# A change to a kernel

A Trainium2 kernel in Tile for eight cores. Each change is traced through the code before it is run; then its result is given, and at the end why.

## The inputs

From the reference program:

~~~python
kernel_name = 'mk_seq_postln_d1_jaxref_r4_8d1ddb'
~~~

The reference program's inputs, by name, type and shape, before any split over the cores:

~~~text
L0_attn_x: bfloat16 [4, 1024, 512]
L0_attn_Wq: bfloat16 [512, 1024]
L0_attn_Wk: bfloat16 [512, 256]
L0_attn_Wv: bfloat16 [512, 256]
L0_attn_Wo: bfloat16 [1024, 512]
L0_attn_lambda_q1: bfloat16 [32]
L0_attn_lambda_k1: bfloat16 [32]
L0_attn_lambda_q2: bfloat16 [32]
L0_attn_lambda_k2: bfloat16 [32]
L0_attn_gn_w: bfloat16 [1024]
L0_attn_gn_b: bfloat16 [1024]
L0_ffn_W_up: bfloat16 [2048, 512]
L0_ffn_W_gate: bfloat16 [2048, 512]
L0_ffn_W_down: bfloat16 [512, 2048]
~~~

## The kernel

This version passes the check below.

~~~python
import math
import ml_dtypes
import numpy as np
import concourse.bass as bass
import concourse.tile as tile
from concourse import mybir
BF = mybir.dt.bfloat16
F32 = mybir.dt.float32
I32 = mybir.dt.int32
ACT = mybir.ActivationFunctionType
ALU = mybir.AluOpType
AX = mybir.AxisListType
ENG = mybir.EngineType
GROUP = [list(range(8))]
T = 1024
SCALE = 1.0 / math.sqrt(32.0)
RL_LO = 1e-30
RL_HI = 1e20
def input_shard_spec():
    j = ("core_b", "hbm")
    r = ("core_a", "core_b", "hbm")
    return {
        "L0_attn_Wq": (None, j),
        "L0_attn_Wk": (None, j),
        "L0_attn_Wv": (None, j),
        "L0_attn_gn_w": (j,),
        "L0_attn_gn_b": (j,),
        "L0_ffn_W_up": (r, None),
        "L0_ffn_W_gate": (r, None),
        "L0_ffn_W_down": (None, r),
    }
def _tables():
    d = np.arange(128) % 32
    inv = 1.0 / 10000.0 ** ((d // 2) * 2 / 32.0)
    ang = inv[:, None] * np.arange(T)[None, :]
    cossin = np.concatenate([np.cos(ang), np.sin(ang)], axis=1)
    rot = np.zeros((128, 128), np.float32)
    for p in range(0, 128, 2):
        rot[p + 1, p] = -1.0
        rot[p, p + 1] = 1.0
    ident = np.eye(128, dtype=np.float32)
    blk = np.kron(np.eye(2), np.ones((64, 64))).astype(np.float32) / 64.0
    bf = ml_dtypes.bfloat16
    return cossin.astype(bf), np.concatenate([rot, ident], axis=1).astype(bf), blk
def kernel(tc, ins, outs):
    nc = tc.nc
    x = ins["L0_attn_x"]
    out = outs[0]
    cossin_np, rotid_np, blk_np = _tables()
    cs_d = nc.inline_tensor(cossin_np, name="cs_tab")
    ri_d = nc.inline_tensor(rotid_np, name="ri_tab")
    bo_d = nc.inline_tensor(blk_np, name="bo_tab")
    with (
        tc.tile_pool(name="const", bufs=1) as cp,
        tc.tile_pool(name="big", bufs=5) as bp,
        tc.tile_pool(name="work", bufs=2) as wp,
        tc.tile_pool(name="psS", bufs=3, space=bass.MemoryType.PSUM) as psS,
        tc.tile_pool(name="psM", bufs=2, space=bass.MemoryType.PSUM) as psM,
        tc.manual_schedule(engines={ENG.PE, ENG.Activation, ENG.Pool, ENG.DVE}),
    ):
        pid = nc.sync.partition_id()
        xt = [bp.tile([128, 8, 512], BF, tag="big", name=f"x{b}") for b in range(2)]
        xsrc = [x[bass.ds((pid // 4) * 2 + b, 1), :, :].rearrange("o (n p) d -> p (o n) d", p=128) for b in range(2)]
        cs_src = cs_d[:, :].rearrange("p (c t) -> p c t", c=2)
        rotid = cp.tile([128, 256], BF, name="rotid")
        rot = rotid[:, 0:128]
        ident = rotid[:, 128:256]
        wk1 = cp.tile([128, 4, 64], BF, name="wk1")
        wq = cp.tile([128, 4, 256], BF, name="wq")
        wv = cp.tile([128, 4, 64], BF, name="wv")
        cs = cp.tile([128, 2, T], BF, name="cs")
        wnat = bp.tile([128, 4, 1024], BF, tag="big", name="wnat")
        wu_n = wnat[:, 0, :].rearrange("p (n d) -> p n d", n=2)
        wg_n = wnat[:, 1, :].rearrange("p (n d) -> p n d", n=2)
        wd_n = wnat[:, 2, :].rearrange("p (n d) -> p n d", n=4)
        lam4 = cp.tile([128, 4, 32], BF, name="lam4")
        gnwb = cp.tile([128, 2, 2], BF, name="gnwb")
        bones = cp.tile([128, 128], F32, name="bones")
        wo = cp.tile([128, 8, 512], BF, name="wo")
        xres = cp.tile([128, 4, 512], BF, name="xres")
        nc.scalar.dma_start(out=rotid[:], in_=ri_d[:, :])
        nc.scalar.dma_start(out=wk1[:], in_=ins["L0_attn_Wk"][:, :].rearrange("(k p) f -> p k f", p=128))
        nc.scalar.dma_start(out=wq[:], in_=ins["L0_attn_Wq"][:, :].rearrange("(k p) f -> p k f", p=128))
        def load_x(b, n0):
            for n in range(n0, n0 + 4, 2):
                nc.sync.dma_start(out=xt[b][:, n : n + 2, :], in_=xsrc[b][:, n : n + 2, :])
        load_x(0, 0)
        nc.sync.dma_start(out=cs[:, :, 0:512], in_=cs_src[:, :, 0:512])
        nc.sync.dma_start(out=wv[:], in_=ins["L0_attn_Wv"][:, :].rearrange("(k p) f -> p k f", p=128))
        load_x(0, 4)
        nc.sync.dma_start(out=cs[:, :, 512:T], in_=cs_src[:, :, 512:T])
        for n, k in enumerate(("q1", "k1", "q2", "k2")):
            nc.sync.dma_start(out=lam4[:, n, :], in_=ins["L0_attn_lambda_" + k][None, :].to_broadcast([128, 32]))
        nc.sync.dma_start(out=wu_n, in_=ins["L0_ffn_W_up"][:, :].rearrange("(n p) d -> p n d", p=128))
        nc.sync.dma_start(out=wg_n, in_=ins["L0_ffn_W_gate"][:, :].rearrange("(n p) d -> p n d", p=128))
        nc.sync.dma_start(out=wd_n, in_=ins["L0_ffn_W_down"][:, :].rearrange("(n p) e -> p n e", p=128))
        load_x(1, 0)
        load_x(1, 4)
        nc.sync.dma_start(out=gnwb[:, 0, :], in_=ins["L0_attn_gn_w"][:].rearrange("(b p) -> p b", p=128))
        nc.sync.dma_start(out=gnwb[:, 1, :], in_=ins["L0_attn_gn_b"][:].rearrange("(b p) -> p b", p=128))
        nc.sync.dma_start(out=bones[:], in_=bo_d[:, :])
        nc.sync.dma_start(out=wo[:], in_=ins["L0_attn_Wo"][:, :].rearrange("(k p) d -> p k d", p=128))
        nc.sync.dma_start(out=xres[:], in_=x[:, bass.ds(pid * 128, 128), :].rearrange("b p d -> p b d"))
        warm = cp.tile([128, 512], BF, name="warm")
        nc.vector.memset(warm[:], 0.0)
        neghalf = cp.tile([128, 2], F32, name="neghalf")
        nc.gpsimd.memset(neghalf[:], -0.5)
        onesf = cp.tile([128, 128], F32, name="onesf")
        nc.gpsimd.memset(onesf[:], 1.0 / (2048 * 512))
        one1 = cp.tile([128, 1], F32, name="one1")
        nc.gpsimd.memset(one1[:], 1.0)
        vaug = []
        for b in range(2):
            va = cp.tile([128, 8, 65], BF, name=f"va{b}")
            nc.gpsimd.memset(va[:, :, 64:65], 1.0)
            vaug.append(va)
        wk = cp.tile([128, 4, 2, 64], BF, name="wk")
        for c in range(2):
            nc.vector.tensor_copy(out=wk[:, :, c, :], in_=wk1[:])
        pwarm = psS.tile([128, 2, 512], F32, tag="S", name="pwarm")
        for n in range(10):
            nc.tensor.matmul(pwarm[:, n % 2, :], lhsT=warm[:, 0:128], rhs=warm[:], start=True, stop=True)
        qk = [cp.tile([128, 3, T], BF, name=f"qr{b}") for b in range(2)]
        class Project:
            def __init__(self, b):
                self.b = b
                self.xT = bp.tile([128, 4, T], BF, tag="big", name=f"xT{b}")
                self.state = {}
            def xpose(self, n, act=False):
                b = self.b
                pt = psM.tile([128, 4, 128], BF, tag="m", name=f"pt{b}_{n}")
                for k in range(4):
                    nc.tensor.transpose(pt[:, k, :], xt[b][:, n, k * 128 : (k + 1) * 128], ident)
                dst = self.xT[:, :, n * 128 : (n + 1) * 128]
                if act:
                    nc.scalar.copy(out=dst, in_=pt[:])
                else:
                    nc.vector.tensor_copy(out=dst, in_=pt[:])
            def proj(self, h, blk, dense=False):
                b = self.b
                if dense:
                    pp = psS.tile([128, 2, 512], F32, tag="S", name=f"pp{b}{h}{blk}")
                    dst, rdst = pp[:, 0, :], pp[:, 1, :]
                else:
                    pp = psM.tile([128, 512], F32, tag="m", name=f"pp{b}{h}{blk}")
                    dst, rdst = pp[:], None
                for k in range(4):
                    w = wk[:, k, :, :] if blk == 2 else wq[:, k, blk * 128 : (blk + 1) * 128]
                    nc.tensor.matmul(dst, lhsT=w, rhs=self.xT[:, k, h * 512 : (h + 1) * 512], start=(k == 0), stop=(k == 3))
                qs = wp.tile([128, 512], BF, tag="qs", bufs=3, name=f"qs{b}{h}{blk}")
                if dense:
                    nc.scalar.copy(out=qs[:], in_=dst)
                else:
                    nc.vector.tensor_copy(out=qs[:], in_=dst)
                t1 = wp.tile([128, 512], BF, tag="t1", name=f"t1{b}{h}{blk}")
                eng = nc.vector if b == 0 else nc.gpsimd
                eng.tensor_tensor(out=t1[:], in0=qs[:], in1=cs[:, 0, h * 512 : h * 512 + 512], op=ALU.mult)
                self.state[h, blk] = (qs, t1, rdst)
            def rope(self, h, blk):
                b, qr = self.b, qk[self.b]
                qs, t1, pr = self.state.pop((h, blk))
                if pr is None:
                    prt = psM.tile([128, 512], F32, tag="m", name=f"pr{b}{h}{blk}")
                    pr = prt[:]
                nc.tensor.matmul(pr, lhsT=rot, rhs=qs[:], start=True, stop=True)
                t2 = wp.tile([128, 512], BF, tag="t2", name=f"t2{b}{h}{blk}")
                nc.vector.tensor_tensor(out=t2[:], in0=pr, in1=cs[:, 1, h * 512 : h * 512 + 512], op=ALU.mult)
                nc.vector.tensor_tensor(out=qr[:, blk, h * 512 : (h + 1) * 512], in0=t1[:], in1=t2[:], op=ALU.add)
            def vproj(self, h):
                b = self.b
                pv = psM.tile([128, 4, 64], F32, tag="m", name=f"pv{b}{h}")
                for n in range(4):
                    for k in range(4):
                        nc.tensor.matmul(pv[:, n, :], lhsT=self.xT[:, k, (4 * h + n) * 128 : (4 * h + n + 1) * 128], rhs=wv[:, k, :], start=(n == 0 and k == 0), stop=(k == 3), skip_group_check=True)
                nc.vector.tensor_copy(out=vaug[b][:, 4 * h : 4 * h + 4, 0:64], in_=pv[:])
            def half_dense(self, h):
                for n in range(4):
                    self.xpose(4 * h + n, act=n % 2 == 1)
                self.proj(h, 2, True)
                self.proj(h, 0, True)
                self.rope(h, 2)
                self.proj(h, 1, True)
                self.rope(h, 0)
                self.vproj(h)
                self.rope(h, 1)
            def half_units(self, h):
                u = [lambda n=n: self.xpose(4 * h + n) for n in range(4)]
                u.append(lambda: self.proj(h, 2))
                u.append(lambda: self.vproj(h))
                u.append(lambda: self.rope(h, 2))
                u.append(lambda: self.proj(h, 0))
                u.append(lambda: self.rope(h, 0))
                u.append(lambda: self.proj(h, 1))
                u.append(lambda: self.rope(h, 1))
                return u
        W = {}
        W["part"] = cp.tile([128, 3], F32, name="wpart")
        def ternary_abs(n):
            nc.scalar.activation(out=wnat[:, 3, :], in_=wnat[:, n, :], func=ACT.Abs, accum_out=W["part"][:, n : n + 1])
        def ternary_gather():
            allp = cp.tile([128, 8, 3], F32, name="allp")
            with tc.collective(replica_groups=GROUP, shared_outs=[allp[:]], sems=1) as cc:
                (s0,) = cc.sems
                inc = cc.remote_dma_broadcast_einops(allp[:], W["part"][:], remote_sem=s0, repeat="R p f -> S p R f")
                cc.wait_inc(s0, inc, acquire=[allp[:]])
            W["allp"] = allp
        def ternary_scale():
            tot = cp.tile([128, 3], F32, name="wtot")
            nc.vector.tensor_reduce(out=tot[:], in_=W["allp"][:].rearrange("p r f -> p f r"), axis=AX.X, op=ALU.add)
            pw = psM.tile([128, 512], F32, tag="m", name="pw")
            nc.tensor.matmul(pw[:, 0:3], lhsT=onesf[:], rhs=tot[:], start=True, stop=True)
            sc = cp.tile([128, 3], F32, name="wsc")
            nc.vector.tensor_scalar(out=sc[:], in0=pw[:, 0:3], scalar1=1e-8, scalar2=None, op0=ALU.add)
            th = cp.tile([128, 2, 3], F32, name="wth")
            nc.vector.tensor_scalar(out=th[:, 0, :], in0=sc[:], scalar1=0.5, scalar2=None, op0=ALU.mult)
            nc.vector.tensor_scalar(out=th[:, 1, :], in0=sc[:], scalar1=-0.5, scalar2=None, op0=ALU.mult)
            ssum = cp.tile([128, 1], F32, name="ssum")
            nc.vector.tensor_tensor(out=ssum[:], in0=sc[:, 1:2], in1=sc[:, 2:3], op=ALU.mult)
            nc.vector.tensor_tensor(out=ssum[:], in0=ssum[:], in1=th[:, 0, 0:1], op=ALU.mult)
            W["th"], W["ssum"] = th, ssum
            W["wsend"] = bp.tile([128, 3072], BF, tag="big", name="wsend")
        def ternary_quant(n, half):
            sl = slice(half * 512, half * 512 + 512)
            w, c, th = wnat[:, n, sl], wnat[:, 3, sl], W["th"]
            nc.vector.tensor_scalar(out=c, in0=w, scalar1=th[:, 1, n : n + 1], scalar2=None, op0=ALU.is_lt)
            nc.vector.scalar_tensor_tensor(out=w, in0=w, scalar=th[:, 0, n : n + 1], in1=c, op0=ALU.is_gt, op1=ALU.subtract)
        def ternary_pose(n, half):
            tq = wnat[:, n, :]
            na, nb = (2, 4) if n < 2 else (4, 2)
            ws = W["wsend"][:, n * 1024 : (n + 1) * 1024].rearrange("p (k a c) -> p a k c", k=nb, a=na)
            ni = na // 2
            pt = psM.tile([128, ni, nb, 128], BF, tag="m", name=f"wtp{n}{half}")
            for i in range(ni):
                for k in range(nb):
                    s = ((half * ni + i) * nb + k) * 128
                    nc.tensor.transpose(pt[:, i, k, :], tq[:, s : s + 128], ident)
            nc.vector.tensor_copy(out=ws[:, half * ni : (half + 1) * ni, :, :], in_=pt[:])
        def ternary_send():
            wall = cp.tile([128, 8, 3072], BF, name="wall")
            with tc.collective(replica_groups=GROUP, shared_outs=[wall[:]], sems=1) as cc:
                (s0,) = cc.sems
                inc = cc.remote_dma_broadcast_einops(wall[:], W["wsend"][:], remote_sem=s0, repeat="R p f -> S p R f")
                cc.wait_inc(s0, inc, acquire=[wall[:]])
            W["wall"] = wall
        OTs = [bp.tile([128, 2, T], BF, tag="OT", bufs=2, name=f"OT{b}") for b in range(2)]
        bst = [cp.tile([128, 2, 2, 6], F32, name=f"bst{b}") for b in range(2)]
        rls = [cp.tile([128, 16, 4], F32, name=f"rl{b}") for b in range(2)]
        Os = {}
        seen = [set(), set()]
        steps = []
        for b in range(2):
            for i in (range(8), (4, 5, 6, 7, 3, 2, 1, 0))[b]:
                for blk in range(2):
                    for j0 in range(0, i + 1, 4):
                        steps.append((b, i, blk, j0, min(4, i + 1 - j0)))
        NS = len(steps)
        Stile, etile, accs = {}, {}, {}
        def scores(u):
            b, i, blk, j0, n = steps[u]
            qr = qk[b]
            S = [psS.tile([128, 2, 512], F32, tag="S", name=f"S{u}_{p}") for p in range(2)]
            for jj in range(n):
                j = j0 + jj
                for rg in range(4):
                    ps = slice(rg * 32, rg * 32 + 32)
                    nc.tensor.matmul(
                        S[rg // 2][:, rg % 2, jj * 128 : (jj + 1) * 128],
                        lhsT=qr[ps, 2, j * 128 : (j + 1) * 128],
                        rhs=qr[ps, blk, i * 128 : (i + 1) * 128],
                        start=True, stop=True, skip_group_check=True,
                    )
            Stile[u] = S
        def exps(u, p):
            b, i, blk, j0, n = steps[u]
            e = wp.tile([128, 2, 512], BF, tag="e", bufs=6, name=f"e{u}_{p}")
            nc.scalar.activation(out=e[:, :, 0 : n * 128], in_=Stile[u][p][:, :, 0 : n * 128], func=ACT.Exp, scale=SCALE)
            if j0 + n == i + 1:
                dg = e[:, :, (n - 1) * 128 : n * 128]
                nc.gpsimd.affine_select(out=dg, in_=dg, pattern=[[0, 2], [1, 128]], compare_op=ALU.is_ge, fill=0.0, base=0, channel_multiplier=-1)
            etile[u, p] = e
        def av(u, p):
            b, i, blk, j0, n = steps[u]
            if j0 == 0 and p == 0:
                accs[b, i, blk] = psM.tile([128, 4, 65], F32, tag="m", name=f"acc{b}{i}{blk}")
            acc = accs[b, i, blk]
            e = etile.pop((u, p))
            for jj in range(n):
                for m in range(2):
                    nc.tensor.matmul(
                        acc[:, 2 * p + m, :],
                        lhsT=e[:, m, jj * 128 : (jj + 1) * 128],
                        rhs=vaug[b][:, j0 + jj, :],
                        start=(j0 == 0 and jj == 0 and p == 0 and m == 0),
                        stop=(j0 + jj == i),
                        skip_group_check=True,
                    )
            if p == 1 and j0 + n == i + 1:
                finish_block(b, i, blk, acc)
        def finish_block(b, i, blk, acc):
            if blk == 0:
                Os[b, i] = wp.tile([128, 2, 128], BF, tag="O", bufs=3, name=f"O{b}{i}")
            O = Os[b, i]
            rl = rls[b][:, 2 * i + blk, :]
            nc.vector.reciprocal(out=rl, in_=acc[:, :, 64])
            nrm = wp.tile([128, 2, 2, 64], F32, tag="nrm", name=f"nrm{b}{i}{blk}")
            nc.vector.tensor_tensor(out=nrm[:].rearrange("p a m f -> p (a m) f"), in0=acc[:, :, 0:64], in1=rl[:, :, None].to_broadcast([128, 4, 64]), op=ALU.mult)
            nc.vector.scalar_tensor_tensor(
                out=O[:, blk, :].rearrange("p (a f) -> p a f", a=2),
                in0=nrm[:, :, 1, :], scalar=nlam[:, 0:1], in1=nrm[:, :, 0, :], op0=ALU.mult, op1=ALU.add,
            )
        def transpose_O(b, i):
            O, OT = Os.pop((b, i)), OTs[b]
            po = psM.tile([128, 2, 128], BF, tag="m", name=f"po{b}{i}")
            for blk in range(2):
                nc.tensor.transpose(po[:, blk, :], O[:, blk, :], ident)
            nc.vector.tensor_copy(out=OT[:, :, i * 128 : (i + 1) * 128], in_=po[:])
            seen[b].add(i)
            q = i // 4
            if all(4 * q + r in seen[b] for r in range(4)):
                for blk in range(2):
                    nc.vector.bn_stats(out=bst[b][:, blk, q, :], in_=OT[:, blk, q * 512 : (q + 1) * 512])
        def guard(b):
            ext = cp.tile([128, 2], F32, name=f"ext{b}")
            flat = rls[b][:].rearrange("p a m -> p (a m)")
            nc.vector.tensor_reduce(out=ext[:, 0:1], in_=flat, axis=AX.X, op=ALU.min)
            nc.vector.tensor_reduce(out=ext[:, 1:2], in_=flat, axis=AX.X, op=ALU.max)
            nc.vector.tensor_scalar(out=ext[:, 0:1], in0=ext[:, 0:1], scalar1=RL_LO, scalar2=None, op0=ALU.is_lt)
            bad = cp.tile([128, 1], F32, name=f"bad{b}")
            nc.vector.scalar_tensor_tensor(out=bad[:], in0=ext[:, 1:2], scalar=RL_HI, in1=ext[:, 0:1], op0=ALU.is_gt, op1=ALU.add)
            pb = psM.tile([1, 1], F32, tag="m", name=f"pb{b}")
            nc.tensor.matmul(pb[:], lhsT=bad[:], rhs=one1[:], start=True, stop=True)
            flag = cp.tile([1, 1], I32, name=f"flag{b}")
            nc.vector.tensor_copy(out=flag[:], in_=pb[:])
            rv = nc.values_load(flag[0:1, 0:1], skip_runtime_bounds_check_because="only compared with zero")
            with tc.If(rv > 0):
                exact_attention(b)
        def exact_attention(b):
            qr, va, OT = qk[b], vaug[b], OTs[b]
            qflat = qr[:].rearrange("p c t -> p (c t)")
            OTflat = OT[:].rearrange("p c t -> p (c t)")
            sx = bp.tile([128, T], F32, tag="big", name=f"xs{b}")
            xe = bp.tile([128, 2, T], BF, tag="big", name=f"xe{b}")
            msk = bp.tile([128, 2 * T], F32, tag="big", name=f"xk{b}")
            mx = wp.tile([128, 1], F32, tag="xm", bufs=1, name=f"xm{b}")
            rl = wp.tile([128, 4], F32, tag="xrl", bufs=1, name=f"xrl{b}")
            nrm = wp.tile([128, 2, 2, 64], F32, tag="xn", bufs=1, name=f"xn{b}")
            O = wp.tile([128, 128], BF, tag="xO", bufs=1, name=f"xO{b}")
            qsel = wp.tile([128, 128], BF, tag="xq", bufs=1, name=f"xq{b}")
            nc.gpsimd.memset(msk[:], 0.0)
            nc.gpsimd.affine_select(out=msk[:], in_=msk[:], pattern=[[-1, 2 * T]], compare_op=ALU.is_ge, fill=-3.0e38, base=T, channel_multiplier=1)
            with tc.For_i(0, 2) as blk:
                with tc.For_i(0, 8) as i:
                    acc = psM.tile([128, 4, 65], F32, tag="m", name=f"xacc{b}")
                    nc.vector.tensor_copy(out=qsel[:], in_=qflat[:, bass.ds(blk * T + i * 128, 128)])
                    for rg in range(4):
                        ps = slice(rg * 32, rg * 32 + 32)
                        for h in range(2):
                            Sx = psM.tile([128, 512], F32, tag="m", name=f"xS{b}{rg}{h}")
                            nc.tensor.matmul(Sx[:], lhsT=qsel[ps, :], rhs=qr[ps, 2, h * 512 : (h + 1) * 512], start=True, stop=True)
                            nc.vector.tensor_tensor(out=sx[:, h * 512 : (h + 1) * 512], in0=Sx[:], in1=msk[:, bass.ds(T - i * 128 + h * 512, 512)], op=ALU.add)
                        nc.vector.tensor_reduce(out=mx[:], in_=sx[:], axis=AX.X, op=ALU.max)
                        nc.vector.tensor_scalar(out=sx[:], in0=sx[:], scalar1=mx[:, 0:1], scalar2=None, op0=ALU.subtract)
                        nc.scalar.activation(out=xe[:, 0, :], in_=sx[:], func=ACT.Exp, scale=SCALE)
                        pt = psM.tile([128, 8, 128], BF, tag="m", name=f"xp{b}{rg}")
                        for j in range(8):
                            nc.tensor.transpose(pt[:, j, :], xe[:, 0, j * 128 : (j + 1) * 128], ident)
                        nc.vector.tensor_copy(out=xe[:, 1, :], in_=pt[:].rearrange("p a b -> p (a b)"))
                        for j in range(8):
                            nc.tensor.matmul(acc[:, rg, :], lhsT=xe[:, 1, j * 128 : (j + 1) * 128], rhs=va[:, j, :], start=(rg == 0 and j == 0), stop=(j == 7), skip_group_check=True)
                    nc.vector.reciprocal(out=rl[:], in_=acc[:, :, 64])
                    nc.vector.tensor_tensor(out=nrm[:].rearrange("p a m f -> p (a m) f"), in0=acc[:, :, 0:64], in1=rl[:, :, None].to_broadcast([128, 4, 64]), op=ALU.mult)
                    nc.vector.scalar_tensor_tensor(
                        out=O[:].rearrange("p (a f) -> p a f", a=2),
                        in0=nrm[:, :, 1, :], scalar=nlam[:, 0:1], in1=nrm[:, :, 0, :], op0=ALU.mult, op1=ALU.add,
                    )
                    po = psM.tile([128, 128], BF, tag="m", name=f"xpo{b}")
                    nc.tensor.transpose(po[:], O[:], ident)
                    nc.vector.tensor_copy(out=OTflat[:, bass.ds(blk * T + i * 128, 128)], in_=po[:])
            for q in range(2):
                for blk in range(2):
                    nc.vector.bn_stats(out=bst[b][:, blk, q, :], in_=OT[:, blk, q * 512 : (q + 1) * 512])
        def group_norm_send(b):
            OT = OTs[b]
            mv = cp.tile([128, 2, 2], F32, name=f"mv{b}")
            for blk in range(2):
                nc.vector.bn_aggr(out=mv[:, blk, :], in_=bst[b][:, blk, :, :].rearrange("p a b -> p (a b)"))
            sq = cp.tile([128, 2, 1], F32, name=f"sq{b}")
            nc.vector.tensor_tensor(out=sq[:], in0=mv[:, :, 0:1], in1=mv[:, :, 0:1], op=ALU.mult)
            nc.vector.tensor_tensor(out=mv[:, :, 1:2], in0=mv[:, :, 1:2], in1=sq[:], op=ALU.add)
            pg = psM.tile([128, 512], F32, tag="m", name=f"pg{b}")
            nc.tensor.matmul(pg[:, 0:4], lhsT=bones[:], rhs=mv[:].rearrange("p a b -> p (a b)"), start=True, stop=True)
            gs = cp.tile([128, 2, 2], F32, name=f"gs{b}")
            nc.vector.tensor_copy(out=gs[:].rearrange("p a b -> p (a b)"), in_=pg[:, 0:4])
            gv = cp.tile([128, 2], F32, name=f"gv{b}")
            nc.vector.tensor_tensor(out=gv[:], in0=gs[:, :, 0], in1=gs[:, :, 0], op=ALU.mult)
            nc.vector.tensor_tensor(out=gv[:], in0=gs[:, :, 1], in1=gv[:], op=ALU.subtract)
            nc.vector.tensor_scalar(out=gv[:], in0=gv[:], scalar1=1e-5, scalar2=None, op0=ALU.add)
            nc.gpsimd.tensor_tensor(out=gv[:], in0=gv[:], in1=neghalf[:], op=ALU.pow)
            ga = cp.tile([128, 2], F32, name=f"ga{b}")
            nc.vector.tensor_tensor(out=ga[:], in0=gv[:], in1=gn08[:, 0, :], op=ALU.mult)
            gc = cp.tile([128, 2], F32, name=f"gc{b}")
            nc.vector.tensor_tensor(out=gc[:], in0=gs[:, :, 0], in1=ga[:], op=ALU.mult)
            nc.vector.tensor_tensor(out=gc[:], in0=gn08[:, 1, :], in1=gc[:], op=ALU.subtract)
            snd = bp.tile([128, 8, 256], BF, tag="snd", bufs=2, name=f"snd{b}")
            for blk in range(2):
                nc.vector.tensor_scalar(
                    out=snd[:, :, blk * 128 : (blk + 1) * 128],
                    in0=OT[:, blk, :].rearrange("p (r t) -> p r t", r=8),
                    scalar1=ga[:, blk : blk + 1], scalar2=gc[:, blk : blk + 1], op0=ALU.mult, op1=ALU.add,
                )
            rcv = cp.tile([128, 8, 256], BF, name=f"rcv{b}")
            col = tc.collective(replica_groups=GROUP, shared_outs=[rcv[:]], sems=1)
            cc = col.__enter__()
            (s0,) = cc.sems
            inc = cc.remote_dma_broadcast_einops(rcv[:], snd[:], remote_sem=s0, rearrange="R p S f -> S p R f")
            rcvs[b] = rcv
            def arrive():
                cc.wait_inc(s0, inc, acquire=[rcv[:]])
                col.__exit__(None, None, None)
            return arrive
        rcvs = {}
        def layernorm(u, o, nm):
            st = wp.tile([128, 6], F32, tag="lnst", name=f"lnst{nm}")
            nc.vector.bn_stats(out=st[:], in_=u)
            mv = wp.tile([128, 2], F32, tag="lnmv", name=f"lnmv{nm}")
            nc.vector.bn_aggr(out=mv[:], in_=st[:])
            rs = wp.tile([128, 1], F32, tag="lnrs", name=f"lnrs{nm}")
            nc.vector.tensor_scalar(out=rs[:], in0=mv[:, 1:2], scalar1=1e-5, scalar2=None, op0=ALU.add)
            nc.gpsimd.tensor_tensor(out=rs[:], in0=rs[:], in1=neghalf[:, 0:1], op=ALU.pow)
            nc.vector.tensor_scalar(out=o, in0=u, scalar1=mv[:, 0:1], scalar2=rs[:, 0:1], op0=ALU.subtract, op1=ALU.mult)
        class Ffn:
            def __init__(self, b):
                self.b = b
                self.x1 = cp.tile([128, 2, 512], BF, name=f"x1{b}")
                self.x1T = cp.tile([128, 4, 256], BF, name=f"x1T{b}")
                self.hid = None
                self.y2 = cp.tile([128, 2, 512], BF, name=f"y2{b}")
                self.oall = {}
            def wo_half(self, g, half):
                b, rcv = self.b, rcvs[self.b]
                W["open"] = half == 0
                if half == 0:
                    self.py = psM.tile([128, 512], F32, tag="m", name=f"py{b}{g}")
                for k in range(4 * half, 4 * half + 4):
                    s, blk = g * 4 + k // 2, k % 2
                    nc.tensor.matmul(self.py[:], lhsT=rcv[:, s, blk * 128 : (blk + 1) * 128], rhs=wo[:, k, :], start=(k == 0), stop=(k == 7))
                if half == 1:
                    u = wp.tile([128, 512], F32, tag="u", name=f"u{b}{g}")
                    nc.vector.tensor_tensor(out=u[:], in0=self.py[:], in1=xres[:, 2 * g + b, :], op=ALU.add)
                    layernorm(u[:], self.x1[:, g, :], f"a{b}{g}")
            def pose(self, g):
                b = self.b
                pt = psM.tile([128, 4, 128], BF, tag="m", name=f"px{b}{g}")
                for k in range(4):
                    nc.tensor.transpose(pt[:, k, :], self.x1[:, g, k * 128 : (k + 1) * 128], ident)
                nc.vector.tensor_copy(out=self.x1T[:, :, g * 128 : (g + 1) * 128], in_=pt[:])
            def expert(self, r, eb, dense):
                b, wall, th_ = self.b, W["wall"], W["th"]
                if self.hid is None:
                    self.hid = bp.tile([128, 16, 256], BF, tag="big", name=f"hid{b}")
                nb = 2 if dense else 1
                N = nb * 256
                if dense:
                    pu = psS.tile([128, 2, 512], F32, tag="S", name=f"pu{b}{r}")
                else:
                    pu = psM.tile([128, 2, 256], F32, tag="m", name=f"pu{b}{r}{eb}")
                for w in range(2):
                    for q in range(nb):
                        for k in range(4):
                            o = w * 1024 + k * 256 + (eb + q) * 128
                            nc.tensor.matmul(
                                pu[:, w, q * 256 : (q + 1) * 256], lhsT=wall[:, r, o : o + 128], rhs=self.x1T[:, k, :],
                                start=(k == 0 and (dense or w == 0) and (q == 0)), stop=(k == 3), skip_group_check=True,
                            )
                th = wp.tile([128, 512], F32, tag="th", name=f"th{b}{r}{eb}")
                nc.scalar.activation(out=th[:, 0:N], in_=pu[:, 0, :], func=ACT.Tanh, scale=th_[:, 0, 0:1])
                ug = wp.tile([128, 512], F32, tag="ug", name=f"ug{b}{r}{eb}")
                nc.vector.scalar_tensor_tensor(out=ug[:, 0:N], in0=th[:, 0:N], scalar=1.0, in1=pu[:, 0, :], op0=ALU.add, op1=ALU.mult)
                nc.vector.tensor_tensor(out=self.hid[:, 2 * r + eb : 2 * r + eb + nb, :].rearrange("p a t -> p (a t)"), in0=ug[:, 0:N], in1=pu[:, 1, :], op=ALU.mult)
            def down(self, g, quarter):
                b, wall = self.b, W["wall"]
                if quarter == 0:
                    self.pd = psM.tile([128, 512], F32, tag="m", name=f"pd{b}{g}")
                for k in range(4 * quarter, 4 * quarter + 4):
                    nc.tensor.matmul(self.pd[:], lhsT=self.hid[:, k, g * 128 : (g + 1) * 128], rhs=wall[:, k // 2, 2048 + (k % 2) * 512 : 2048 + (k % 2) * 512 + 512], start=(k == 0), stop=(k == 15))
                if quarter == 3:
                    z = wp.tile([128, 512], F32, tag="u", name=f"z{b}{g}")
                    nc.vector.scalar_tensor_tensor(out=z[:], in0=self.pd[:], scalar=W["ssum"][:, 0:1], in1=self.x1[:, g, :], op0=ALU.mult, op1=ALU.add)
                    layernorm(z[:], self.y2[:, g, :], f"b{b}{g}")
            def gather_out(self, g):
                oall = bp.tile([128, 8, 512], BF, tag="big", name=f"oall{self.b}{g}")
                col = tc.collective(replica_groups=GROUP, shared_outs=[oall[:]], sems=1)
                cc = col.__enter__()
                (s0,) = cc.sems
                inc = cc.remote_dma_broadcast_einops(oall[:], self.y2[:, g, :], remote_sem=s0, repeat="R p f -> S p R f")
                def store():
                    cc.wait_inc(s0, inc, acquire=[oall[:]])
                    col.__exit__(None, None, None)
                    nc.sync.dma_start(out=out[2 * g + self.b, :, :].rearrange("(r p) d -> p r d", p=128), in_=oall[:])
                return store
        P0, P1 = Project(0), Project(1)
        P0.half_dense(0)
        lprod = cp.tile([128, 2, 32], F32, name="lprod")
        lsum = cp.tile([128, 2], F32, name="lsum")
        lexp = cp.tile([128, 2], F32, name="lexp")
        nlam = cp.tile([128, 1], F32, name="nlam")
        gn08 = cp.tile([128, 2, 2], F32, name="gn08")
        def lambdas():
            nc.vector.tensor_tensor(out=lprod[:], in0=lam4[:, 0:4:2, :], in1=lam4[:, 1:4:2, :], op=ALU.mult)
            nc.vector.tensor_reduce(out=lsum[:], in_=lprod[:], axis=AX.X, op=ALU.add)
            nc.scalar.activation(out=lexp[:], in_=lsum[:], func=ACT.Exp)
            nc.vector.tensor_tensor(out=nlam[:], in0=lexp[:, 1:2], in1=lexp[:, 0:1], op=ALU.subtract)
            nc.vector.tensor_scalar(out=nlam[:], in0=nlam[:], scalar1=-0.2, scalar2=None, op0=ALU.add)
        ffn0, ffn1 = Ffn(0), Ffn(1)
        fill = [(0, f) for f in P0.half_units(1)]
        body = P1.half_units(0) + P1.half_units(1)
        tern = [ternary_scale]
        for n in range(3):
            for h in range(2):
                tern.append(lambda n=n, h=h: ternary_quant(n, h))
            for h in range(2):
                tern.append(lambda n=n, h=h: ternary_pose(n, h))
        tern.append(ternary_send)
        mix = []
        bi = ti = 0
        while bi < len(body) or ti < len(tern):
            if ti * len(body) <= bi * len(tern) and ti < len(tern):
                mix.append(tern[ti])
                ti += 1
            else:
                mix.append(body[bi])
                bi += 1
        fill += [(8, f) for f in mix]
        late = []
        def pop(u):
            for q in (fill,) if W.get("open") else (late, fill):
                if q and q[0][0] <= u:
                    q.pop(0)[1]()
                    return True
            return False
        def ends_block(st):
            return st[3] + st[4] == st[1] + 1
        scores(0)
        arrive = [None, None]
        for u in range(NS):
            b, i, blk, j0, n = steps[u]
            exps(u, 0)
            exps(u, 1)
            if u == 0:
                lambdas()
            if 1 <= u <= 3:
                ternary_abs(u - 1)
            if u == 5:
                ternary_gather()
            if u == 20:
                nc.vector.tensor_scalar(out=gn08[:], in0=gnwb[:], scalar1=0.8, scalar2=None, op0=ALU.mult)
            if u + 1 < NS:
                scores(u + 1)
            if u < 24:
                pop(u)
            elif late:
                pop(u)
            if u > 0:
                av(u - 1, 1)
                pb, pi, pblk = steps[u - 1][:3]
                if pblk == 1 and ends_block(steps[u - 1]):
                    late.append((u + 1, lambda pb=pb, pi=pi: transpose_O(pb, pi)))
            if u == 26:
                assert not late and not fill
                guard(0)
                arrive[0] = group_norm_send(0)
            if u == 30:
                arrive[0]()
                fill += [(0, lambda g=g, h=h: ffn0.wo_half(g, h)) for g in range(2) for h in range(2)]
                fill += [(0, lambda: ffn0.pose(0)), (0, lambda: ffn0.pose(1))]
                fill += [(0, lambda r=r, e=e: ffn0.expert(r, e, False)) for r in range(8) for e in range(2)]
            if u < 24 or (u < NS - 8 and fill):
                pop(u)
                if u < 24:
                    lim = 6 if u <= 6 else 22
                    while len([f for f in fill if f[0] <= u]) > max(0, 2 * (lim - u)):
                        pop(u)
            av(u, 0)
        av(NS - 1, 1)
        while late:
            pop(NS)
        transpose_O(1, 0)
        guard(1)
        arrive[1] = group_norm_send(1)
        while fill:
            pop(NS)
        for g in range(2):
            for q in range(4):
                ffn0.down(g, q)
        arrive[1]()
        for g in range(2):
            for h in range(2):
                ffn1.wo_half(g, h)
        ffn0.gather_out(0)()
        ffn0.gather_out(1)()
        ffn1.pose(0)
        ffn1.pose(1)
        for r in range(8):
            ffn1.expert(r, 0, True)
        for g in range(2):
            for q in range(4):
                ffn1.down(g, q)
            ffn1.gather_out(g)()
~~~

## The check

Each version is built for the chip and then run in the instruction-level simulator with its race detector on. The run must end, and the outputs must be finite and agree with the reference within bounds. A version can fail by a data race, a semaphore race, a deadlock, NaN or inf, wrong values, a read of memory that it has not written, or a refusal by the build. The simulator fills memory that was never written with NaN and refuses most reads of bytes that still belong to an earlier tile. Tile gives a tile its slot at its first write; tiles of one tag take their slots in the order in which the code first writes them, while other ready work may be reordered; a deadlock over slots is found when the kernel is built. The race detector takes semaphore waits and drains, with what follows from them, as order. Queue order serves between TensorE's matmuls and transposes, except in the row-tile case below; on another engine it does not order a compute instruction's write after an earlier compute instruction's read, whatever the distance. It also counts as data races, when nothing orders them, two engines on one PSUM bank and 32-partition quadrant, reads included; two matmuls from different row tiles of one tiling mode into one bank and quadrant; and two Pool instructions in which different Q7 cores both read or both write the same 16 partitions, the cores being counted from each operand's start partition. A wait on an engine's compute instruction covers its earlier compute instructions. Most reads of SBUF or PSUM bytes last written under another tensor's name are refused, padding included.

## Change 1, to the kernel above

~~~diff
--- before.py
+++ after.py
@@ -128,10 +128,11 @@
                 self.state = {}
             def xpose(self, n, act=False):
                 b = self.b
-                pt = psM.tile([128, 4, 128], BF, tag="m", name=f"pt{b}_{n}")
-                for k in range(4):
-                    nc.tensor.transpose(pt[:, k, :], xt[b][:, n, k * 128 : (k + 1) * 128], ident)
-                dst = self.xT[:, :, n * 128 : (n + 1) * 128]
+                pt = psM.tile([128, 2, 4, 128], BF, tag="m", name=f"pt{b}_{n}")
+                for a in range(2):
+                    for k in range(4):
+                        nc.tensor.transpose(pt[:, a, k, :], xt[b][:, n + a, k * 128 : (k + 1) * 128], ident)
+                dst = self.xT[:, :, n * 128 : (n + 2) * 128].rearrange("p k (a c) -> p a k c", a=2)
                 if act:
                     nc.scalar.copy(out=dst, in_=pt[:])
                 else:
@@ -174,8 +175,8 @@
                         nc.tensor.matmul(pv[:, n, :], lhsT=self.xT[:, k, (4 * h + n) * 128 : (4 * h + n + 1) * 128], rhs=wv[:, k, :], start=(n == 0 and k == 0), stop=(k == 3), skip_group_check=True)
                 nc.vector.tensor_copy(out=vaug[b][:, 4 * h : 4 * h + 4, 0:64], in_=pv[:])
             def half_dense(self, h):
-                for n in range(4):
-                    self.xpose(4 * h + n, act=n % 2 == 1)
+                self.xpose(4 * h)
+                self.xpose(4 * h + 2, act=True)
                 self.proj(h, 2, True)
                 self.proj(h, 0, True)
                 self.rope(h, 2)
@@ -184,7 +185,7 @@
                 self.vproj(h)
                 self.rope(h, 1)
             def half_units(self, h):
-                u = [lambda n=n: self.xpose(4 * h + n) for n in range(4)]
+                u = [lambda n=n: self.xpose(4 * h + 2 * n) for n in range(2)]
                 u.append(lambda: self.proj(h, 2))
                 u.append(lambda: self.vproj(h))
                 u.append(lambda: self.rope(h, 2))
@@ -224,17 +225,16 @@
             w, c, th = wnat[:, n, sl], wnat[:, 3, sl], W["th"]
             nc.vector.tensor_scalar(out=c, in0=w, scalar1=th[:, 1, n : n + 1], scalar2=None, op0=ALU.is_lt)
             nc.vector.scalar_tensor_tensor(out=w, in0=w, scalar=th[:, 0, n : n + 1], in1=c, op0=ALU.is_gt, op1=ALU.subtract)
-        def ternary_pose(n, half):
+        def ternary_pose(n):
             tq = wnat[:, n, :]
             na, nb = (2, 4) if n < 2 else (4, 2)
             ws = W["wsend"][:, n * 1024 : (n + 1) * 1024].rearrange("p (k a c) -> p a k c", k=nb, a=na)
-            ni = na // 2
-            pt = psM.tile([128, ni, nb, 128], BF, tag="m", name=f"wtp{n}{half}")
-            for i in range(ni):
+            pt = psM.tile([128, na, nb, 128], BF, tag="m", name=f"wtp{n}")
+            for i in range(na):
                 for k in range(nb):
-                    s = ((half * ni + i) * nb + k) * 128
+                    s = (i * nb + k) * 128
                     nc.tensor.transpose(pt[:, i, k, :], tq[:, s : s + 128], ident)
-            nc.vector.tensor_copy(out=ws[:, half * ni : (half + 1) * ni, :, :], in_=pt[:])
+            nc.vector.tensor_copy(out=ws, in_=pt[:])
         def ternary_send():
             wall = cp.tile([128, 8, 3072], BF, name="wall")
             with tc.collective(replica_groups=GROUP, shared_outs=[wall[:]], sems=1) as cc:
@@ -272,7 +272,7 @@
             Stile[u] = S
         def exps(u, p):
             b, i, blk, j0, n = steps[u]
-            e = wp.tile([128, 2, 512], BF, tag="e", bufs=6, name=f"e{u}_{p}")
+            e = wp.tile([128, 2, 512], BF, tag="e", bufs=7, name=f"e{u}_{p}")
             nc.scalar.activation(out=e[:, :, 0 : n * 128], in_=Stile[u][p][:, :, 0 : n * 128], func=ACT.Exp, scale=SCALE)
             if j0 + n == i + 1:
                 dg = e[:, :, (n - 1) * 128 : n * 128]
@@ -301,13 +301,14 @@
                 Os[b, i] = wp.tile([128, 2, 128], BF, tag="O", bufs=3, name=f"O{b}{i}")
             O = Os[b, i]
             rl = rls[b][:, 2 * i + blk, :]
-            nc.vector.reciprocal(out=rl, in_=acc[:, :, 64])
+            ac = wp.tile([128, 4, 65], F32, tag="ac", bufs=2, name=f"ac{b}{i}{blk}")
+            nc.vector.tensor_copy(out=ac[:], in_=acc[:])
+            nc.vector.reciprocal(out=rl, in_=ac[:, :, 64])
+            cf = wp.tile([128, 4], F32, tag="cf", name=f"cf{b}{i}{blk}")
+            nc.vector.tensor_tensor(out=cf[:], in0=rl, in1=lamrow[:], op=ALU.mult)
             nrm = wp.tile([128, 2, 2, 64], F32, tag="nrm", name=f"nrm{b}{i}{blk}")
-            nc.vector.tensor_tensor(out=nrm[:].rearrange("p a m f -> p (a m) f"), in0=acc[:, :, 0:64], in1=rl[:, :, None].to_broadcast([128, 4, 64]), op=ALU.mult)
-            nc.vector.scalar_tensor_tensor(
-                out=O[:, blk, :].rearrange("p (a f) -> p a f", a=2),
-                in0=nrm[:, :, 1, :], scalar=nlam[:, 0:1], in1=nrm[:, :, 0, :], op0=ALU.mult, op1=ALU.add,
-            )
+            nc.gpsimd.tensor_tensor(out=nrm[:].rearrange("p a m f -> p (a m) f"), in0=ac[:, :, 0:64], in1=cf[:, :, None].to_broadcast([128, 4, 64]), op=ALU.mult)
+            nc.gpsimd.tensor_tensor(out=O[:, blk, :].rearrange("p (a f) -> p a f", a=2), in0=nrm[:, :, 0, :], in1=nrm[:, :, 1, :], op=ALU.add)
         def transpose_O(b, i):
             O, OT = Os.pop((b, i)), OTs[b]
             po = psM.tile([128, 2, 128], BF, tag="m", name=f"po{b}{i}")
@@ -379,7 +380,7 @@
             for q in range(2):
                 for blk in range(2):
                     nc.vector.bn_stats(out=bst[b][:, blk, q, :], in_=OT[:, blk, q * 512 : (q + 1) * 512])
-        def group_norm_send(b):
+        def group_norm(b):
             OT = OTs[b]
             mv = cp.tile([128, 2, 2], F32, name=f"mv{b}")
             for blk in range(2):
@@ -408,6 +409,9 @@
                     in0=OT[:, blk, :].rearrange("p (r t) -> p r t", r=8),
                     scalar1=ga[:, blk : blk + 1], scalar2=gc[:, blk : blk + 1], op0=ALU.mult, op1=ALU.add,
                 )
+            W["snd", b] = snd
+        def norm_send(b):
+            snd = W["snd", b]
             rcv = cp.tile([128, 8, 256], BF, name=f"rcv{b}")
             col = tc.collective(replica_groups=GROUP, shared_outs=[rcv[:]], sems=1)
             cc = col.__enter__()
@@ -504,6 +508,7 @@
         lsum = cp.tile([128, 2], F32, name="lsum")
         lexp = cp.tile([128, 2], F32, name="lexp")
         nlam = cp.tile([128, 1], F32, name="nlam")
+        lamrow = cp.tile([128, 4], F32, name="lamrow")
         gn08 = cp.tile([128, 2, 2], F32, name="gn08")
         def lambdas():
             nc.vector.tensor_tensor(out=lprod[:], in0=lam4[:, 0:4:2, :], in1=lam4[:, 1:4:2, :], op=ALU.mult)
@@ -511,29 +516,15 @@
             nc.scalar.activation(out=lexp[:], in_=lsum[:], func=ACT.Exp)
             nc.vector.tensor_tensor(out=nlam[:], in0=lexp[:, 1:2], in1=lexp[:, 0:1], op=ALU.subtract)
             nc.vector.tensor_scalar(out=nlam[:], in0=nlam[:], scalar1=-0.2, scalar2=None, op0=ALU.add)
+            nc.vector.memset(lamrow[:], 1.0)
+            nc.vector.tensor_copy(out=lamrow[:, 1:4:2], in_=nlam[:].to_broadcast([128, 2]))
         ffn0, ffn1 = Ffn(0), Ffn(1)
         fill = [(0, f) for f in P0.half_units(1)]
-        body = P1.half_units(0) + P1.half_units(1)
-        tern = [ternary_scale]
-        for n in range(3):
-            for h in range(2):
-                tern.append(lambda n=n, h=h: ternary_quant(n, h))
-            for h in range(2):
-                tern.append(lambda n=n, h=h: ternary_pose(n, h))
-        tern.append(ternary_send)
-        mix = []
-        bi = ti = 0
-        while bi < len(body) or ti < len(tern):
-            if ti * len(body) <= bi * len(tern) and ti < len(tern):
-                mix.append(tern[ti])
-                ti += 1
-            else:
-                mix.append(body[bi])
-                bi += 1
-        fill += [(8, f) for f in mix]
+        fill += [(7, f) for f in P1.half_units(0) + P1.half_units(1)]
+        tern = [(8, ternary_scale)] + [(11 + 2 * n, lambda n=n: ternary_pose(n)) for n in range(3)]
         late = []
         def pop(u):
-            for q in (fill,) if W.get("open") else (late, fill):
+            for q in (fill,) if W.get("open") else (late, tern, fill):
                 if q and q[0][0] <= u:
                     q.pop(0)[1]()
                     return True
@@ -542,25 +533,28 @@
             return st[3] + st[4] == st[1] + 1
         scores(0)
         arrive = [None, None]
-        for u in range(NS):
-            b, i, blk, j0, n = steps[u]
-            exps(u, 0)
-            exps(u, 1)
+        for u in range(NS + 1):
+            if u < NS:
+                exps(u, 0)
+                exps(u, 1)
             if u == 0:
                 lambdas()
             if 1 <= u <= 3:
                 ternary_abs(u - 1)
             if u == 5:
                 ternary_gather()
+            if 9 <= u < 15:
+                ternary_quant((u - 9) // 2, (u - 9) % 2)
+            if u == 18:
+                ternary_send()
             if u == 20:
                 nc.vector.tensor_scalar(out=gn08[:], in0=gnwb[:], scalar1=0.8, scalar2=None, op0=ALU.mult)
             if u + 1 < NS:
                 scores(u + 1)
-            if u < 24:
-                pop(u)
-            elif late:
+            if late or tern and tern[0][0] <= u or u < 7:
                 pop(u)
             if u > 0:
+                av(u - 1, 0)
                 av(u - 1, 1)
                 pb, pi, pblk = steps[u - 1][:3]
                 if pblk == 1 and ends_block(steps[u - 1]):
@@ -568,8 +562,10 @@
             if u == 26:
                 assert not late and not fill
                 guard(0)
-                arrive[0] = group_norm_send(0)
-            if u == 30:
+                group_norm(0)
+            if u == 28:
+                arrive[0] = norm_send(0)
+            if u == 32:
                 arrive[0]()
                 fill += [(0, lambda g=g, h=h: ffn0.wo_half(g, h)) for g in range(2) for h in range(2)]
                 fill += [(0, lambda: ffn0.pose(0)), (0, lambda: ffn0.pose(1))]
@@ -578,15 +574,13 @@
                 pop(u)
                 if u < 24:
                     lim = 6 if u <= 6 else 22
-                    while len([f for f in fill if f[0] <= u]) > max(0, 2 * (lim - u)):
+                    while len([f for f in fill if f[0] <= u]) > max(0, (1 + (u < 7)) * (lim - u)):
                         pop(u)
-            av(u, 0)
-        av(NS - 1, 1)
         while late:
-            pop(NS)
-        transpose_O(1, 0)
+            pop(NS + 1)
         guard(1)
-        arrive[1] = group_norm_send(1)
+        group_norm(1)
+        arrive[1] = norm_send(1)
         while fill:
             pop(NS)
         for g in range(2):
~~~

### Trace

1. The hunks in order.
 - `xpose` moves two n-blocks through one `psM` tile `[128, 2, 4, 128]`, with a four-dim destination in `xT`.
 - `half_dense` and `half_units` call it twice per half.
 - `ternary_pose(n)` merges its halves into one tile and one copy.
 - Tag `e` goes from 6 to 7 slots.
 - `finish_block` copies `acc` to a new SBUF tile `ac`, forms `cf = rl * lamrow`, and does multiply and add on Pool.
 - `group_norm_send` splits into `group_norm` and `norm_send` through `W["snd", b]`.
 - `lamrow` is created and filled in `lambdas`.
 - The mixed list becomes `fill` (P1 from step 7), `tern`, and direct quants and send.
 - The main loop runs NS+1 trips, with both `av` calls one trip late. Send moves to u=28, arrival to u=32, and the tail is trimmed.

2. Bank size and indices. `pt` has 2*4*128*2 = 2048 bytes, one bank. In `half_units(1)`, n = 0, 1 gives blocks 4,5 and 6,7. Destination `(n + 2) * 128` ends at 1024. `"p k (a c) -> p a k c"` matches `pt` order. Packed transposes never accumulate, so the clearing of bits by each is harmless, as the Trainium skill's PSUM page states. The copies have three free dims, which the 4-D operand layout holds, on ScalarE too. For `ternary_pose(2)`, na=4 and nb=2, s runs 0..896 and `ws` is `[p, 4, 2, 128]`: the earlier halves joined.

3. SBUF space, in bytes per partition rounded to 32.
 - `const`: up to `wk` 25504; `qr` 12288 gives 37792; the ternary small tiles 256; `wall` 49152 gives 87200; `bst` and `rl` 704; nine small pairs 576; `rcv` 8192; `x1`, `x1T`, `y2` 12288; lambda tiles 416. Sum 109376.
 - `big`: 5*8192 + 2*4096 + 2*4096 = 57344.
 - `work`: qs, t1, t2 7168; e 7*2048 = 14336; O 1536; nrm 2048; ac 2112; cf 64; exact-path tiles 1600; layernorm 192; u, th, ug 12288. Sum 41344.
 - Total 208064 against about 208 KiB (about 212,800). It fits by about 4,800.

4. Steps: b=0 has u=0..7 (i=0..3) and 8..23 (i=4..7, four each). b=1 has 24..39 (i=4..7) and 40..47 (i=3..0). NS=48. Is each P0 unit of half 1 issued before `scores(8)` at u=7? There are 9 units; at u=6 the limit is `2 * (6 - 6)` = 0, so all are popped. Those go before `av(8, ...)` at u=9 as well.

5. Is `W["th"]` set before `ternary_quant` at u=9? Blocks ending with blk 1 are steps 1, 3, 5, 7, 11, 15, 19, 23, so `late` is appended at u=2, 4, 6, 8, 12, 16, 20, 24 with thresholds one higher. At u=7 the entry with threshold 7 goes. At u=8 `late` is empty at the first pop, so `ternary_scale` runs, after the gather at u=5. Quants: n=0 at 9, 10; n=1 at 11, 12; n=2 at 13, 14. Pose 0 pops at u=11. At u=13 the first pop takes `late` and the second takes pose 1. Pose 2 goes at 15. Each pose follows both its quants, and `ternary_send` at 18 follows all three.

6. Does P1 finish before `scores(24)` at u=23, and does `assert not late and not fill` hold? The limit is `22 - u`: 15 units left after u=7, 14 after 8, 9 after 13 (the while loop pops one), 4 after 18, 0 after 22. The `late` entry of u=24 has threshold 25 and goes at u=25. Both lists are empty at 26, and `transpose_O(0, 7)` has filled `bst` for `group_norm(0)`.

7. Big slots: five. First writes are x0, wnat, x1, xT0, xT1 (u=7), then `wsend` (u=11). x0's last transpose is before u=7, so `wsend` takes a slot already released by earlier work. The three exact-path tiles at u=26 find xT0, x1, xT1 and wnat finished. No cycle.

8. `psM` has two slots. Could `acc`, `py` and a third tile be open together, with PE waiting on itself? `acc` spans two trips for two-chunk blocks.
 - u=32: `av(31)` closes its block, then `wo_half(0, 0)` opens `py`.
 - u=33: `late` is nonempty, but `W["open"]` restricts the pop to `fill`, so `wo_half(0, 1)` closes `py`. `av(32)` then opens `acc`, and `transpose_O(1, 5)` uses the other slot.
 - u=34: `av(33)` closes, then `wo_half(1, 0)` opens.
 - u=35: no `late`, so no first pop; `av(34)` opens `acc` beside `py`; the next pop closes `py`. Two at most.
 - u=36..39: pose and expert need one slot beside `acc`.
 At u=26 step 25 has closed its block, leaving both slots for the guard's conditional. `psS` order is unchanged.

9. Tail. At u=48 `exps` is skipped, `scores` too, and `av(47)` closes the last block; `late` gets threshold 49. `pop(NS + 1)` = 49 takes it, with `W["open"]` false, so the removed `transpose_O(1, 0)` is still done once. The last `late` entries of i=3, 2, 1 go at 43, 45 and 47 (step 41's is appended at 42). All eight i are in `seen[1]` before `guard(1)`.

10. `finish_block`. Who writes `ac`? DVE copies all 4*65 columns of `acc`, each written by matmuls. `lamrow` is memset to 1.0, then columns 1 and 3 receive `nlam`, at u=0, before the first use at u=1. Index is 2*p+m, so m=1 carries `nlam`; the sum of both halves equals the former expression. Pool reads only SBUF, since PSUM is closed to it; the new copy serves exactly that.

11. Do the two Pool instructions race through `nrm`? All operands start at partition 0, so each core reads what it wrote itself and no two Q7 cores touch the same 16 partitions; the read of `nrm` after its write is ordered by the wait that Tile adds for a tracked tile. Reuse of `ac` and `cf` slots crosses Pool and DVE, that of `nrm` is Pool after Pool, and Tile's tracked releases depend on all accessors, supplying those waits. The PE transpose of `O` reads the same tracked tile.

12. Collective windows. `norm_send(0)` is entered at 28 and `arrive[0]()` closes it at 32; the ternary send closed at 18 and the guard's `tc.If` is at 26, so none nests. `snd` is written in `group_norm` and passed under the same tile. `sems=1` and the wait amount are as before.

13. Forecast: no fault was found. The riskiest new accesses are the Pool reads of `ac` and `nrm`, closed by `nc.vector.tensor_copy(out=ac[:], in_=acc[:])` and tracked tiles; next is the two-slot `psM` order, closed by the `W["open"]` test in `pop`. The remaining doubt is the SBUF margin. A pass is expected.

Verdict before the run: it passes the check (chance of passing: 86 in 100).

### Result

The version passed the check.

## Why change 1 passed

A near version deadlocked:

~~~text
concourse.bass_interp.DeadlockException: Deadlock detected!
Tile xS000_1724 (needed by I-1685, BassTileConditionalBlock from kernel.py::336) is waiting for a slot of tag 'm' of pool 'psM' (bufs=2); only 1 of that tag's slots is held (by acc141_1651), but this control-flow block can't start until as many are free as its body uses.
If the tiles on a line above must be live at the same time, raise bufs= for their tag or give some of them another tag.
Core 0, ins I-1843, InstBNStatsAggregate from kernel.py::387 deadlocked waiting for instruction I-1838, InstBNStats from kernel.py::382 to complete in instruction I-1843
[cut]
~~~

From that version to this one:

~~~diff
--- before.py
+++ after.py
@@ -560,5 +560,5 @@
                 if pblk == 1 and ends_block(steps[u - 1]):
                     late.append((u + 1, lambda pb=pb, pi=pi: transpose_O(pb, pi)))
-            if u == 27:
+            if u == 26:
                 assert not late and not fill
                 guard(0)
~~~

The easiest place to break was the guard. `guard(0)` opens `with tc.If(rv > 0)`, whose body takes `psM` tag `m` tiles. By the message, such a block cannot start until as many slots of the tag are free as its body uses; with `bufs=2`, one held slot blocks it.

The line that keeps this right is `if u == 26:`. Batch 1, i=4 is steps 24, 25 (blk 0) and 26, 27 (blk 1). At u=26 the trip has just run `av(25, 0)` and `av(25, 1)`. Step 25 satisfies `j0 + n == i + 1`, so `finish_block` has issued the last read of acc(1,4,0), and acc(1,4,1) does not exist yet. Both slots can come free using only earlier code.

The near version has `if u == 27:`. There `av(26, 0)` has written acc(1,4,1), which is `acc141` in the message. Its last matmuls and its copy belong to step 27, issued at u=28, behind the conditional. The block waits for the slot and the slot's release waits behind the block. The stuck `InstBNStatsAggregate` is `bn_aggr` in `group_norm`, likely waiting on the `bn_stats` that ends `exact_attention`. The deadlock rule comes from the message and `bufs=2` from the code. Whether the exact arm gives right values if taken is not shown by this result.

On a chip. No chip run of this version is shown, and a pass in the simulator leaves that open.

The trace in hindsight. The forecast was right. Step 8 decided it: "At u=26 step 25 has closed its block, leaving both slots for the guard's conditional" is the very fact the near version breaks. Step 6's counts for the assert hold on recount: 15, 14, 9, 4, 0 units left, and `late` emptied at u=25. Step 3's 208064 bytes and about 4,800 spare also recount. Step 13 ranked the Pool reads above the slot order and credited `W["open"]`, but that test serves the `py` trips, while the guard rests on `u == 26`. The pass settles the SBUF margin doubt for the build.

To carry over. When `av` calls or a `tc.If` call are moved in a step loop, list which `psM` tiles are open at the conditional: an accumulator finished only by later code must not hold a slot that the block's body needs.
